# A change to a kernel

A Trainium2 kernel in raw Bass. Each change is traced through the code before it is run; then its result is given, and at the end why.

## The inputs

From the reference program:

~~~python
kernel_name = 'mk_decoder_preln_d1_seqx_r4_5d173c'
~~~

The reference program's inputs, by name, type and shape:

~~~text
x: float32 [8, 512, 256]
ctx_1024: float32 [8, 64, 256]
L0_attn_Wqa: float32 [256, 64]
L0_attn_Wqb: float32 [64, 256]
L0_attn_Wkva: float32 [256, 32]
L0_attn_Wkvb: float32 [32, 128]
L0_attn_Wout: float32 [256, 256]
L0_attn_bout: float32 [256]
L0_xattn_wq: float32 [256, 1024]
L0_xattn_wk: float32 [256, 1024]
L0_xattn_wv: float32 [256, 1024]
L0_xattn_wo: float32 [1024, 256]
L0_xattn_bo: float32 [256]
L0_xattn_w1: float32 [256, 1024]
L0_xattn_b1: float32 [1024]
L0_xattn_w2: float32 [1024, 256]
L0_xattn_b2: float32 [256]
L0_xattn_ln1_g: float32 [256]
L0_xattn_ln1_b: float32 [256]
L0_xattn_ln2_g: float32 [256]
L0_xattn_ln2_b: float32 [256]
L0_ffn_W1: float32 [1024, 256]
L0_ffn_b1: float32 [1024]
L0_ffn_W2: float32 [256, 1024]
L0_ffn_b2: float32 [256]
~~~

## The kernel

This version passes the check below. Parts that the changes do not touch are left out, as marked.

~~~python
from collections import namedtuple
from contextlib import ExitStack
import numpy as np
import concourse.bass as bass
from concourse import mybir
F32 = mybir.dt.float32
F32R = mybir.dt.float32r
BF16 = mybir.dt.bfloat16
ALU = mybir.AluOpType
ACT = mybir.ActivationFunctionType
AX_X = mybir.AxisListType.X
P = 128
B = 8
S = 512
# ... lines 15 to 23 left out
R = QL + KVL
# ... lines 25 to 27 left out
XT = XI // P
# ... lines 29 to 37 left out
MROWS = 3
# ... lines 39 to 64 left out
def project_phase(nc, a, scr):
    with ExitStack() as ctx:
# ... lines 67 to 70 left out
        def sem(name):
            return ctx.enter_context(nc.semaphore("p1_" + name))
# ... lines 73 to 96 left out
        low = sb("low", [R, 2, S], F32)
# ... lines 98 to 193 left out
        def _(dve):
# ... lines 195 to 216 left out
            for src, n in ((wq, E), (wq_swap, E), (wk, KW), (wk_swap, KW)):
# ... lines 218 to 220 left out
                last = nc.vector.tensor_tensor(wl[:, at:at + n], src[:, :], wh[:, at:at + n].bitcast(F32), ALU.subtract)
# ... lines 222 to 234 left out
            def normalise(k):
                dve.wait_ge(rstd_ready, 1)
                dve.sem_inc(rstd_ready, -1)
                for t in range(TT):
                    last = nc.vector.tensor_scalar(xn[:, k, t, :], x[:, k, t, :], mv[:, k, t, 0:1],
                                                   rstd[:, k, t:t + 1], ALU.subtract, ALU.mult)
                last.then_inc(xn_ready, 1)
                nc.vector.engine_nop().then_inc(x_free, 1)
            def low_part(k):
                dve.wait_ge(low_ready, 1)
                dve.sem_inc(low_ready, -1)
                nc.vector.tensor_tensor(lowl[:, k, :], low[:, k, :], lowh[:, k, :].bitcast(F32), ALU.subtract).then_inc(low_parts, 1)
            def pair(ahead):
                for step in range(RING + 3):
# ... lines 249 to 256 left out
                    if 2 <= step < RING + 2:
# ... lines 258 to 261 left out
                        nc.vector.tensor_tensor(rem[0:rows, n], rot[0:rows, n], part[0][0:rows, n],
                                                ALU.subtract).then_inc(rem_ready, 1)
                    if step >= 3:
# ... lines 265 to 268 left out
                        nc.vector.tensor_tensor(part[2][0:rows, n], rem[0:rows, n], part[1][0:rows, n],
                                                ALU.subtract).then_inc(parts_ready, 1)
# ... lines 271 to 309 left out
        def _(act):
# ... lines 311 to 314 left out
            def transposed(k):
                act.wait_ge(T_ready, 1)
                act.sem_inc(T_ready, -1)
                nc.scalar.activation(xnT[:, k, 0, :], psT[0][:, :], ACT.Copy)
                nc.scalar.activation(xnT[:, k, 1, :], psT[1][:, :], ACT.Copy).then_inc(xnT_ready, 1)
            def low_rank(k):
                act.wait_ge(L_ready, 1)
                act.sem_inc(L_ready, -1)
                nc.scalar.activation(low[:, k, :], low_bank[k][0:R, :], ACT.Copy)
                nc.scalar.activation(lowh[:, k, :], low_bank[k][0:R, :], ACT.Copy).then_inc(low_ready, 1)
            def pair(ahead):
                for step in range(RING + 2):
                    if step < RING:
                        k, u = divmod(step, UNITS)
                        rows = P if u < 2 else KW
                        if u == 0:
# ... lines 331 to 334 left out
                            nc.scalar.activation(v[:, k, :, :, 0:D].rearrange("p g t d -> p t g d"), psV[:, :, :, :],
                                                 ACT.Copy).then_inc(V_free, 1)
# ... lines 337 to 343 left out
                        nc.scalar.activation(part[0][0:rows, step], rot[0:rows, step], ACT.Copy).then_inc(hi_ready, 1)
                    if step == RING and ahead:
                        transposed(1)
                    if step >= 2:
# ... lines 348 to 351 left out
                        nc.scalar.activation(part[1][0:rows, n], rem[0:rows, n], ACT.Copy).then_inc(mid_ready, 1)
# ... lines 353 to 363 left out
        def _(pe):
# ... lines 365 to 379 left out
            def values(k):
                pe.wait_ge(V_free, 1)
                pe.sem_inc(V_free, -1)
                for t in range(TT):
                    last = nc.tensor.matmul(psV[:, t, :, :].rearrange("p g d -> p (g d)"), low[:, k, t * P:(t + 1) * P],
# ... lines 385 to 437 left out
def attend_phase(nc, a, scr, splits, split_sems):
    with ExitStack() as ctx:
# ... lines 440 to 443 left out
        def sem(name):
            return ctx.enter_context(nc.semaphore("p2_" + name))
# ... lines 446 to 463 left out
        stage = [sb(f"stage{i}", [P, SPLIT], F32) for i in range(2)]
# ... lines 465 to 500 left out
        def place(s, turn=True):
            return s + 1 if turn and s >= TURN else s
# ... lines 503 to 599 left out
        def _(pool):
# ... lines 601 to 606 left out
            def split(g):
                rows = mx[:, g * G:(g + 1) * G, :].rearrange("p h t -> p (h t)")
                hi, mid, low = (msplit[:, g, i, :] for i in range(MROWS))
# ... lines 610 to 614 left out
                nc.gpsimd.tensor_tensor(mrem[:, :], rows, hi, ALU.subtract).then_inc(pool_step, 1)
# ... lines 616 to 620 left out
                nc.gpsimd.tensor_tensor(low, mrem[:, :], mid, ALU.subtract).then_inc(split_ready, 1)
# ... lines 622 to 646 left out
        def _(act):
# ... lines 648 to 652 left out
            def out(g):
# ... lines 654 to 657 left out
                nc.scalar.activation(o[:, g % 2, :], psO[:, :], ACT.Copy).then_inc(o_ready, 1)
            def maxima(bank, g):
                act.wait_ge(S_ready, 1)
                act.sem_inc(S_ready, -1)
                nc.scalar.activation(mrows[:, g, :], bank[0:MROWS * NG, 0:P], ACT.Copy).then_inc(exp_done, 1)
                act.drain().then_inc(m_ready, 1)
            def batch(first, has_next):
                for g in range(KVH):
                    turn = g + 1 < KVH or has_next
                    for s, (j, r0, n) in enumerate(SUNITS):
# ... lines 668 to 673 left out
                        nc.scalar.activation(probs[:, g % 2, at:at + n * w], psS[place(s, turn) % SB][:, 0:n * w], ACT.Exp,
# ... lines 675 to 686 left out
        def _(pe):
# ... lines 688 to 732 left out
            WAITED = (KVH - 1) * RING + place(LAST[1]) + 1
            def batch(k, first, has_next):
# ... lines 735 to 744 left out
                for g in range(KVH):
# ... lines 746 to 751 left out
                    for s in range(len(SUNITS)):
                        if turn and s == TURN:
                            maxima(ring(TURN, start), (g + 1) % KVH)
                        score_cols(ring(place(s, turn), start), k, g, s)
                        if rows and s in ROWS_AT:
                            score_rows(*ahead, ROWS_AT.index(s))
                        if s == PV2_AT and (g >= 1 or not first):
                            for j in (2, 3):
                                exps(start - RING + place(LAST[j]) + 1)
                                values(k if g >= 1 else 1 - k, (g - 1) % KVH, j)
                        if s == PV0_AT:
                            exps(start + place(OUT_AT + 1, turn) + 1)
                            values(k, g, 0)
                        if s == PV1_AT:
                            exps(start + place(LAST[1], turn) + 1)
# ... lines 767 to 790 left out
def prepare_phase(nc, a, scr, w, cw):
    with ExitStack() as ctx:
# ... lines 793 to 796 left out
        def sem(name):
            return ctx.enter_context(nc.semaphore("p3_" + name))
# ... lines 799 to 847 left out
        stage = [nh[:, i].bitcast(F32).rearrange("p t n -> p (t n)") for i in range(2)]
# ... lines 849 to 942 left out
        def _(act):
# ... lines 944 to 953 left out
            nc.scalar.activation(w["all_columns"][:, :], psMN[MN_BANKS - 1][:, 0:w["ncols"]], ACT.Copy).then_inc(cols_done, 1)
            act.wait_ge(cols_done, 1)
            act.sem_inc(cols_done, -1)
            for u in units:
# ... lines 958 to 966 left out
                elif u[0] == K_:
# ... lines 968 to 974 left out
                    nc.scalar.activation(k[:, t % 2, cols], tile[:, :], ACT.Copy)
# ... lines 976 to 978 left out
                elif u[0] == V_:
# ... lines 980 to 982 left out
                    nc.scalar.activation(v[:, t % 2, i * S:(i + 1) * S], tile[:, :], ACT.Copy).then_inc(KV_free, 1)
                    if i == 1:
                        act.drain().then_inc(v_ready, 1)
                    if t == 0 and i == 1:
                        act.wait_ge(wo_in, 16)
                        act.sem_inc(wo_in, -16)
                        nc.scalar.activation(woh[:, :, :], wo[:, :, :], ACT.Copy).then_inc(woh_ready, 1)
# ... lines 990 to 992 left out
                elif u[0] == M_:
# ... lines 994 to 997 left out
                    for side in range(2):
                        r = slice(side * XD, (side + 1) * XD)
                        last = nc.scalar.activation(bdh[r, 4 * i:4 * i + 4, r], m[r, :, r], ACT.Copy)
                    last.then_inc(bdh_ready, 1)
                elif u[0] == N_:
# ... lines 1003 to 1011 left out
                    nc.scalar.activation(nh[:, z, 2 * i:2 * i + 2, :].rearrange("p t n -> p (t n)"), tile[:, :],
                                         ACT.Copy).then_inc(nh_ready, 1)
        @block.vector
        def _(dve):
# ... lines 1016 to 1033 left out
            def ternary(tile, i, cc, nn):
# ... lines 1035 to 1041 left out
                nc.vector.scalar_tensor_tensor(out=tern, in0=stage[i], scalar=half[:, 0:1], in1=tern,
                                               op0=ALU.is_gt, op1=ALU.subtract).then_inc(tern_ready, 1)
# ... lines 1044 to 1059 left out
            for t in range(NTILE):
                last = nc.vector.tensor_scalar(cx[:, t, :], cx[:, t, :], mv[:, t, 0:1], rstd[:, t:t + 1], ALU.subtract, ALU.mult)
            last.then_inc(cn_ready, 1)
            for u in units:
                tile = bank[u][0]
                if u[0] == C_:
# ... lines 1066 to 1068 left out
                    nc.vector.tensor_tensor(cnl[:, c, :], cnT[:, c, :], cnh[:, c, :].bitcast(F32), ALU.subtract
# ... lines 1070 to 1074 left out
                elif u[0] == T_:
                    _, i, q = u
                    if i == 0 and q == 0:
# ... lines 1078 to 1080 left out
                        nc.vector.tensor_tensor(wol[:, :, :], wo[:, :, :], woh[:, :, :].bitcast(F32), ALU.subtract).then_inc(wo_parts, 1)
# ... lines 1082 to 1088 left out
                elif u[0] == M_:
# ... lines 1090 to 1093 left out
                    for side in range(2):
                        r = slice(side * XD, (side + 1) * XD)
                        last = nc.vector.tensor_tensor(bdl[r, 4 * i:4 * i + 4, r], m[r, :, r],
                                                       bdh[r, 4 * i:4 * i + 4, r].bitcast(F32), ALU.subtract)
                    last.then_inc(bd_ready, 1)
                    nc.vector.engine_nop().then_inc(MN_free, 1)
                elif u[0] == N_:
# ... lines 1101 to 1104 left out
                    nc.vector.tensor_tensor(nl[:, z, cols, :].rearrange("p t n -> p (t n)"), tile[:, :],
                                            nh[:, z, cols, :].rearrange("p t n -> p (t n)").bitcast(F32), ALU.subtract
# ... lines 1107 to 1170 left out
                                dst, src = tile[:, (y * 2 + c) * P:(y * 2 + c + 1) * P], raw[:, c, (2 * q + y) * P:(2 * q + y + 1) * P]
                            last = nc.tensor.transpose(dst, src, ident[:, :])
                    last.then_inc(ternT_ready, 1)
                elif u[0] == M_:
                    _, t, z, i = u
                    if (z, i) == (0, 0):
                        pe.wait_ge(kn_ready, 1)
                        pe.sem_inc(kn_ready, -1)
                        pe.wait_ge(v_ready, 1)
                        pe.sem_inc(v_ready, -1)
                    rows = slice(z * CTX, (z + 1) * CTX)
                    for y in range(4):
                        cols = slice((4 * i + y) * P, (4 * i + y + 1) * P)
                        last = nc.tensor.matmul(tile[:, y * P:(y + 1) * P], v[rows, t % 2, cols], k[rows, t % 2, cols],
                                                start=True, stop=True)
                    last.then_inc(M_ready, 1)
                elif u[0] == N_:
                    _, t, z, i = u
                    if (t, z, i) == (0, 0, 0):
                        pe.wait_ge(wo_parts, 1)
                        pe.sem_inc(wo_parts, -1)
                    if i % 2 == 0:
                        pe.wait_ge(bd_ready, 1)
                        pe.sem_inc(bd_ready, -1)
                    for y in range(2):
                        x = 2 * i + y
                        dst = tile[:, y * E:(y + 1) * E]
                        nc.tensor.matmul(dst, bdh[:, x, :], woh[:, x, :], start=True, stop=False)
                        nc.tensor.matmul(dst, bdh[:, x, :], wol[:, x, :], start=False, stop=False)
                        last = nc.tensor.matmul(dst, bdl[:, x, :], woh[:, x, :], start=False, stop=True)
                    last.then_inc(N_ready, 1)
            pe.wait_ge(KV_free, KV_BANKS)
            pe.sem_inc(KV_free, -KV_BANKS)
            pe.wait_ge(MN_free, MN_BANKS)
            pe.sem_inc(MN_free, -MN_BANKS)
def mix_phase(nc, a, scr, w, out):
    with ExitStack() as ctx:
        def sb(name, shape, dt):
            return ctx.enter_context(nc.sbuf_tensor("p4_" + name, shape, dt))
        def ps(name, shape):
            return ctx.enter_context(nc.psum_tensor("p4_" + name, shape, F32))
        def sem(name):
            return ctx.enter_context(nc.semaphore("p4_" + name))
        LAG = 3
        SQ = 4
        Q, M, X, T = "query", "mlp", "cross", "ternary"
        Stage = namedtuple("Stage", "name kind first pair")
        QUERY, TERNARY = Stage("query", Q, 0, 0), Stage("ternary", T, 0, 1)
        MLP, CROSS = Stage("mlp", M, 2, 0), Stage("cross", X, 1, 1)
        LAST_CROSS = Stage("last cross", X, 2, 0)
        MLP_6, MLP_7 = Stage("mlp 6", M, 1, 1), Stage("mlp 7", M, 0, 0)
        TERNARY_6, TERNARY_7 = Stage("ternary 6", T, 2, 1), Stage("ternary 7", T, 1, 0)
        ROUND_0, ROUND_1, ROUND = (QUERY, CROSS), (QUERY, MLP, CROSS), (QUERY, TERNARY, MLP, CROSS)
# ... lines 1224 to 1230 stand in the diff
        eps = sb("eps", [P, TT], F32)
        mhalf = sb("mhalf", [P, TT], F32)
        biases = sb("biases", [P, 4, E], F32)
        select = sb("select", [P, XT, 32], F32)
        signs = sb("signs", [P, 4], F32)
        minus = signs[:, 0:1]
        o = sb("o", [P, C, S], F32)
        oh, ol = sb("oh", [P, C, S], F32R), sb("ol", [P, C, S], F32R)
        xin = sb("xin", [P, TT, E], F32)
        x1 = sb("x1", [P, TT, E], F32)
        q0 = sb("q0", [P, TT, E], F32)
        z = sb("z", [P, TT, E], F32)
        base = sb("base", [P, TT, E], F32)
        x1b = sb("x1b", [P, TT, E], F32)
        x2 = sb("x2", [P, TT, E], F32)
        stats = sb("stats", [P, TT, 6], F32)
        mv1, mv2, mv3 = (sb(f"mv{i}", [P, TT, 2], F32) for i in (1, 2, 3))
        var1, var2, var3 = (sb(f"var{i}", [P, TT], F32) for i in (1, 2, 3))
        rstd1, rstd2, rstd3 = (sb(f"rstd{i}", [P, TT], F32) for i in (1, 2, 3))
        both1 = sb("both1", [P, TT], F32)
        feat = sb("feat", [P, C, S], F32)
        fh, fl = sb("fh", [P, C, S], F32R), sb("fl", [P, C, S], F32R)
        bh, bl = sb("bh", [P, C, S], F32R), sb("bl", [P, C, S], F32R)
        th, tl = sb("th", [P, C, S], F32R), sb("tl", [P, C, S], F32R)
        q = sb("q", [P, XT, S], F32)
        sq = sb("sq", [P, SQ, S], F32)
        h = sb("h", [P, LAG, S], F32)
        hh, hl = sb("hh", [P, LAG, S], F32R), sb("hl", [P, LAG, S], F32R)
        nw = [sb(f"n{i}", [P, XT, E], F32R) for i in range(2)]
        n2 = sb("n2", [P, P], F32)
        rh, rs = sb("rh", [P, P], F32R), sb("rs", [P, S], F32R)
        psG = [ps(f"psG{i}", [P, S]) for i in range(LAG)]
        psY = [ps(f"psY{i}", [P, S]) for i in range(4)]
        psT = ps("psT", [P, S])
        sums = psY[2 * S_PAIR]
        const_in = sem("const_in")
        bias_in = sem("bias_in")
        consts = sem("consts")
        xb_ready = sem("xb_ready")
        x2_go = sem("x2_go")
        x2b_ready = sem("x2b_ready")
        act_go = sem("act_go")
        pool_go = sem("pool_go")
        o_in = sem("o_in")
        x_in = sem("x_in")
        ox_free = sem("ox_free")
        n_in = sem("n_in")
        n_free = sem("n_free")
        out_ready = sem("out_ready")
        out_done = sem("out_done")
        step = sem("step")
        pool_step = sem("pool_step")
        o_parts = sem("o_parts")
        var1_ready, var2_ready, var3_ready = (sem(f"var{i}_ready") for i in (1, 2, 3))
        rs1_ready, rs2_ready, rs3_ready = (sem(f"rs{i}_ready") for i in (1, 2, 3))
        q0_ready = sem("q0_ready")
        T_free = sem("T_free")
        x1b_ready = sem("x1b_ready")
        q0b_ready = sem("q0b_ready")
        cross_added = sem("cross_added")
        base_ready = sem("base_ready")
        z_ready = sem("z_ready")
        T_ready = sem("T_ready")
        z_done = sem("z_done")
        z_parts = sem("z_parts")
        q_ready = sem("q_ready")
        sq_ready = sem("sq_ready")
        sq_free = sem("sq_free")
        n2_ready = sem("n2_ready")
        norm_ready = sem("norm_ready")
# ... lines 1301 to 1308 stand in the diff
        attn_ready = sem("attn_ready")
        mlp_ready = sem("mlp_ready")
        cross_ready = sem("cross_ready")
        ffn_ready = sem("ffn_ready")
        pair_free = [sem(f"pair_free{i}") for i in range(2)]
        bias_rows = ("L0_attn_bout", "L0_xattn_bo", "L0_xattn_b2", "L0_ffn_b2")
        BOUT, BO, B2, FB2 = range(4)
        block = ctx.enter_context(nc.Block())
        @block.sync
        def _(sp):
            def load_o(b):
                for c in range(C):
                    heads = slice(c * H // C, (c + 1) * H // C)
                    sp.dma_start(o[:, c, :], scr["o"][b].rearrange("g (r x) t -> (g r) x t", r=G)[heads, 0:D, :]).then_inc(o_in, 16)
                    sp.dma_start(ol[:, c, :].bitcast(F32), scr["rden"][b, heads, :].unsqueeze(1).broadcast_to([H // C, D, S])
                                 ).then_inc(o_in, 16)
            def load_x(b):
                sp.dma_start(xin[:, :, :], a["x"][b].rearrange("(t p) f -> p t f", p=P)).then_inc(x_in, 16)
            def load_n(b):
                for i in range(2):
                    sp.dma_start(nw[i][:, :, :].rearrange("p t n -> p (t n)").bitcast(F32), scr["n"][b, i]).then_inc(n_in, 16)
            def store(b, rows):
                sp.wait_ge(out_ready, 1)
                sp.sem_inc(out_ready, -1)
                sp.dma_start(out[b].rearrange("(t p) f -> p t f", p=P), rows[:, :, :]).then_inc(out_done, 16)
            def next_n(b):
                sp.wait_ge(n_free, 1)
                sp.sem_inc(n_free, -1)
                load_n(b)
            def next_o(b):
                sp.wait_ge(ox_free, 1)
                sp.sem_inc(ox_free, -1)
                load_o(b)
                load_x(b)
            load_o(0)
            load_x(0)
            sp.dma_start(ident[:, :], a["ident"]).then_inc(const_in, 16)
            for i, name in enumerate(bias_rows):
                sp.dma_start(biases[:, i, :], a[name].unsqueeze(0).broadcast_to([P, E])).then_inc(bias_in, 16)
            sp.dma_start(select[:, :, :].rearrange("p (i t) n -> p i (t n)", i=2), a["selectors"][XT:XT + 2].rearrange("i p m -> p i m")
                         ).then_inc(const_in, 16)
            sp.dma_start(signs[:, :], a["selectors"][XT + 2, :, 0:4]).then_inc(const_in, 16)
            load_n(0)
            next_o(1)
            next_o(2)
            next_n(1)
            next_o(3)
            with sp.Fori(2, B - 2) as b:
                next_n(b)
                store(b - 2, x2)
                next_o(b + 2)
            next_n(B - 2)
            store(B - 4, x2)
            next_n(B - 1)
            store(B - 3, x2)
            store(B - 2, x2)
            store(B - 1, xin)
            sp.wait_ge(out_done, 2 * 16)
        @block.gpsimd
        def _(pool):
            def then(*args):
                nc.gpsimd.tensor_tensor(*args).then_inc(pool_step, 1)
                pool.wait_ge(pool_step, 1)
                pool.sem_inc(pool_step, -1)
            def rsqrt(mv, var, rstd, var_ready, rs_ready):
                pool.wait_ge(var_ready, 1)
                pool.sem_inc(var_ready, -1)
                then(var[:, :], mv[:, :, 1], eps[:, :], ALU.add)
                nc.gpsimd.tensor_tensor(rstd[:, :], var[:, :], mhalf[:, :], ALU.pow).then_inc(rs_ready, 1)
            def rsqrt_twice():
                pool.wait_ge(var1_ready, 1)
                pool.sem_inc(var1_ready, -1)
                then(var1[:, :], mv1[:, :, 1], eps[:, :], ALU.add)
                then(rstd1[:, :], var1[:, :], mhalf[:, :], ALU.pow)
                then(var1[:, :], rstd1[:, :], rstd1[:, :], ALU.mult)
                then(var1[:, :], var1[:, :], mv1[:, :, 1], ALU.mult)
                then(var1[:, :], var1[:, :], eps[:, :], ALU.add)
                then(var1[:, :], var1[:, :], mhalf[:, :], ALU.pow)
                nc.gpsimd.tensor_tensor(both1[:, :], var1[:, :], rstd1[:, :], ALU.mult).then_inc(rs1_ready, 1)
            def biased(dst, src, bias):
                return nc.gpsimd.tensor_tensor(dst[:, :, :], src[:, :, :], biases[:, bias, :].unsqueeze(1).broadcast_to([P, TT, E]), ALU.add)
            def rows_in():
# ... lines 1391 to 1400 stand in the diff
                pool.sem_inc(x2_go, -1)
                biased(rows, rows, FB2).then_inc(x2b_ready, 1)
            def cross_rows(dst):
                pool.wait_ge(cross_added, 1)
                pool.sem_inc(cross_added, -1)
                nc.gpsimd.tensor_tensor(dst[:, :, :], q0[:, :, :], x1b[:, :, :], ALU.add).then_inc(base_ready, 1)
                rsqrt(mv2, var2, rstd2, var2_ready, rs2_ready)
            def q0_rows():
                pool.wait_ge(q0_ready, 1)
# ... lines 1410 to 1441 stand in the diff
            pool.wait_ge(bias_in, 16 * 4)
            pool.sem_inc(bias_in, -(16 * 4))
            rows_in()
            pool.wait_ge(pool_go, 1)
            pool.sem_inc(pool_go, -1)
            rsqrt_twice()
            round_0()
            round_1()
            with pool.Fori(2, B - 1):
                round_()
            last_round()
        @block.scalar
        def _(act):
            def gelu(bias, s, m):
                act.wait_ge(g_ready, 1)
                act.sem_inc(g_ready, -1)
                nc.scalar.activation(h[:, s, :], psG[s][:, :], ACT.Gelu, bias=bias[:, m:m + 1])
                nc.scalar.activation(hh[:, s, :], psG[s][:, :], ACT.Gelu, bias=bias[:, m:m + 1]).then_inc(h_ready, 1)
            def norms():
                act.wait_ge(n2_ready, 1)
                act.sem_inc(n2_ready, -1)
                nc.scalar.activation(n2[:, :], sums[:, 0:P], ACT.Sqrt).then_inc(norm_ready, 1)
            def affine(hi, g, b, c):
                act.wait_ge(T_ready, 1)
                act.sem_inc(T_ready, -1)
                nc.scalar.activation(feat[:, c, :], psT[:, :], ACT.Identity, bias=b[:, c:c + 1], scale=g[:, c:c + 1])
                nc.scalar.activation(hi[:, c, :], psT[:, :], ACT.Identity, bias=b[:, c:c + 1], scale=g[:, c:c + 1]).then_inc(z_done, 1)
                act.drain().then_inc(T_free, 1)
            def plain(hi, c):
                act.wait_ge(T_ready, 1)
                act.sem_inc(T_ready, -1)
                nc.scalar.activation(hi[:, c, :], psT[:, :], ACT.Copy).then_inc(z_done, 1)
            def query(m):
                act.wait_ge(q_ready, 1)
                act.sem_inc(q_ready, -1)
                s = place(QUERY, m)
                nc.scalar.activation(q[:, m, :], psG[s][:, :], ACT.Copy)
                if m >= SQ and m % 2 == 0:
                    act.wait_ge(sq_free, 1)
                    act.sem_inc(sq_free, -1)
                nc.scalar.activation(sq[:, m % SQ, :], psG[s][:, :], ACT.Square).then_inc(sq_ready, 1)
            def cross(stage, m):
# ... lines 1484 to 1490 stand in the diff
                norms()
                for m in range(XT):
                    cross(CROSS, m)
                    if m == 5:
                        affine(fh, w["ln1_g"], w["ln1_b"], 0)
                    if m == 7:
                        affine(fh, w["ln1_g"], w["ln1_b"], 1)
            def round_1():
                for m in range(XT):
                    query(m)
                    if m == 4:
                        affine(bh, w["ln2_g"], w["ln2_b"], 0)
                    if m == 6:
                        affine(bh, w["ln2_g"], w["ln2_b"], 1)
                mlp(True)
                for m in range(XT):
                    cross(CROSS, m)
            def queries_and_ternary():
                for m in range(XT):
                    query(m)
                    if m == 2:
                        plain(th, 0)
                    if m == 4:
                        plain(th, 1)
                for m in range(XT):
                    gelu(w["fb1"], place(TERNARY, m), m)
                    if m == 0:
                        norms()
                    if m == 1:
                        affine(bh, w["ln2_g"], w["ln2_b"], 0)
                    if m == 3:
                        affine(bh, w["ln2_g"], w["ln2_b"], 1)
            def mlp(second):
                for m in range(XT):
                    gelu(w["b1"], place(MLP, m), m)
                    if m == 1 and second:
                        norms()
                    if m == 6:
                        affine(fh, w["ln1_g"], w["ln1_b"], 0)
                    if m == 7:
                        affine(fh, w["ln1_g"], w["ln1_b"], 1)
            def round_():
                queries_and_ternary()
                mlp(False)
                for m in range(XT):
                    cross(CROSS, m)
            def last_round():
                queries_and_ternary()
                for m in range(XT):
                    cross(LAST_CROSS, m)
                for m in range(XT):
                    gelu(w["b1"], place(MLP_6, m), m)
                    if m in (4, 6):
                        affine(th, w["ln2_g"], w["ln2_b"], (4, 6).index(m))
                for m in range(XT):
                    gelu(w["b1"], place(MLP_7, m), m)
                    if m in (4, 6):
                        plain(bh, (4, 6).index(m))
                for m in range(XT):
                    gelu(w["fb1"], place(TERNARY_6, m), m)
                    if m in (5, 7):
                        plain(th, (5, 7).index(m))
                for m in range(XT):
                    gelu(w["fb1"], place(TERNARY_7, m), m)
# ... lines 1555 to 1564 left out
        def _(dve):
# ... lines 1566 to 1576 left out
            def o_low():
                nc.vector.tensor_tensor(ol[:, :, :], o[:, :, :], oh[:, :, :].bitcast(F32), ALU.subtract).then_inc(o_parts, 1)
# ... lines 1579 to 1597 left out
            def normalise(dst, src, mv, rstd, tiles):
                for t in tiles:
                    last = nc.vector.tensor_scalar(dst[:, t, :], src[:, t, :], mv[:, t, 0:1], rstd[:, t:t + 1],
                                                   ALU.subtract, ALU.mult)
                return last
            def affine_low(lo, hi, c):
                dve.wait_ge(z_done, 1)
                dve.sem_inc(z_done, -1)
                nc.vector.tensor_tensor(lo[:, c, :], feat[:, c, :], hi[:, c, :].bitcast(F32), ALU.subtract).then_inc(z_parts, 1)
            def plain_low(lo, hi, c):
                dve.wait_ge(z_done, 1)
                dve.sem_inc(z_done, -1)
                nc.vector.tensor_tensor(lo[:, c, :], psT[:, :], hi[:, c, :].bitcast(F32), ALU.subtract).then_inc(z_parts, 1)
                nc.vector.engine_nop().then_inc(T_free, 1)
            def hidden(s):
                dve.wait_ge(h_ready, 1)
                dve.sem_inc(h_ready, -1)
                nc.vector.tensor_tensor(hl[:, s, :], h[:, s, :], hh[:, s, :].bitcast(F32), ALU.subtract).then_inc(h_parts, 1)
# ... lines 1616 to 1632 left out
            def scaled_low(s):
                dve.wait_ge(qh_dve, 1)
                dve.sem_inc(qh_dve, -1)
                nc.vector.tensor_tensor(hl[:, s, :], h[:, s, :], hh[:, s, :].bitcast(F32), ALU.subtract).then_inc(qn_dve, 1)
# ... lines 1637 to 1643 left out
                nc.vector.engine_nop().then_inc(pair_free[stage.pair], 1)
            def x2_rows(stage):
                dve.wait_ge(out_done, 16)
                dve.sem_inc(out_done, -16)
                mlp_rows(stage, x2, base)
            def z3(src):
                dve.wait_ge(rs3_ready, 1)
                dve.sem_inc(rs3_ready, -1)
                normalise(z, src, mv3, rstd3, range(TT)).then_inc(z_ready, 1)
                nc.vector.engine_nop().then_inc(x2_go, 1)
            def attention_added(first):
                if not first:
                    dve.wait_ge(x1b_ready, 1)
                    dve.sem_inc(x1b_ready, -1)
                dve.wait_ge(xb_ready, 1)
                dve.sem_inc(xb_ready, -1)
                dve.wait_ge(attn_ready, 1)
                dve.sem_inc(attn_ready, -1)
                stepped(add_rows(x1, A_PAIR, xin))
                nc.vector.engine_nop().then_inc(pair_free[A_PAIR], 1)
                nc.vector.engine_nop().then_inc(ox_free, 1)
                moments_of(x1, mv1, var1_ready)
            def z1():
                dve.wait_ge(rs1_ready, 1)
                dve.sem_inc(rs1_ready, -1)
                normalise(z, x1, mv1, both1, range(TT)).then_inc(z_ready, 1)
            def q0_rows(first):
                if not first:
                    dve.wait_ge(base_ready, 1)
                    dve.sem_inc(base_ready, -1)
                normalise(q0, x1, mv1, rstd1, range(TT)).then_inc(q0_ready, 1)
            def cross_rows(stage):
                dve.wait_ge(q0b_ready, 1)
                dve.sem_inc(q0b_ready, -1)
                dve.wait_ge(cross_ready, 1)
                dve.sem_inc(cross_ready, -1)
                stepped(add_rows(q0, stage.pair, q0))
                nc.vector.engine_nop().then_inc(pair_free[stage.pair], 1)
                nc.vector.engine_nop().then_inc(n_free, 1)
                nc.vector.engine_nop().then_inc(cross_added, 1)
                moments_of(q0, mv2, var2_ready)
            def z2():
                dve.wait_ge(rs2_ready, 1)
                dve.sem_inc(rs2_ready, -1)
                normalise(z, q0, mv2, rstd2, range(TT)).then_inc(z_ready, 1)
            def output_rows(stage, rows):
                dve.wait_ge(x2b_ready, 1)
                dve.sem_inc(x2b_ready, -1)
                dve.wait_ge(ffn_ready, 1)
                dve.sem_inc(ffn_ready, -1)
                stepped(add_rows(rows, stage.pair, rows))
                nc.vector.engine_nop().then_inc(pair_free[stage.pair], 1)
                nc.vector.engine_nop().then_inc(out_ready, 1)
# ... lines 1697 to 1703 stand in the diff
                prepare_o()
                inverses()
                norm_blocks()
                attention_added(False)
                for m in range(XT):
                    cross(CROSS, m)
                    if m == 3:
                        z1()
                    if m == 6:
                        affine_low(fl, fh, 0)
                    if m == 7:
                        affine_low(fl, fh, 1)
            def round_1():
                prepare_o()
                cross_rows(CROSS)
                z2()
                for c in range(C):
                    affine_low(bl, bh, c)
                q0_rows(False)
                for m in range(XT):
                    hidden(place(MLP, m))
                    if m == 1:
                        inverses()
                        norm_blocks()
                    mlp(m)
                for m in range(XT):
                    cross(CROSS, m)
            def queries_and_ternary(more):
                x2_rows(MLP)
                moments_of(x2, mv3, var3_ready)
                z3(x2)
                cross_rows(CROSS)
                for c in range(C):
                    plain_low(tl, th, c)
                z2()
                for m in range(XT):
                    hidden(place(TERNARY, m))
                    if more and m < C:
                        divide(m)
                    if m == 2:
                        affine_low(bl, bh, 0)
                    if m == 3:
                        inverses()
                    if m == 4:
                        norm_blocks()
                    if m == 5:
                        affine_low(bl, bh, 1)
                        if more:
                            o_high()
                    if more and m == 6:
                        o_low()
                    if m == 7:
                        q0_rows(False)
# ... lines 1757 to 1765 left out
            def round_():
                queries_and_ternary(True)
                for m in range(XT):
                    hidden(place(MLP, m))
# ... lines 1770 to 1772 left out
                for m in range(XT):
                    cross(CROSS, m)
            def last_round():
                queries_and_ternary(False)
                for m in range(XT):
                    cross(LAST_CROSS, m)
                output_rows(TERNARY, x2)
                for m in range(XT):
                    hidden(place(MLP_6, m))
                    if m == 1:
                        cross_rows(LAST_CROSS)
# ... lines 1784 to 1789 left out
                for m in range(XT):
                    hidden(place(MLP_7, m))
# ... lines 1792 to 1799 left out
                for m in range(XT):
                    hidden(place(TERNARY_6, m))
# ... lines 1802 to 1808 left out
                for m in range(XT):
                    hidden(place(TERNARY_7, m))
# ... lines 1811 to 1833 left out
        def _(pe):
# ... lines 1835 to 1861 left out
                pe.wait_ge(T_free, 1)
                pe.sem_inc(T_free, -1)
                transpose_rows(0)
            def z_second():
                pe.wait_ge(T_free, 1)
                pe.sem_inc(T_free, -1)
                transpose_rows(1)
            def z_split():
                pe.wait_ge(z_parts, C)
                pe.sem_inc(z_parts, -C)
            def attention_rows():
                pe.wait_ge(o_parts, 1)
                pe.sem_inc(o_parts, -1)
                open_rows(A_PAIR)
                for k in range(C):
                    last = rows_of(A_PAIR, oh[:, k, :], ol[:, k, :], *w["wout"], k, k == C - 1)
                last.then_inc(attn_ready, 1)
            def head_sums(j):
                if j == 0:
                    open_rows(S_PAIR)
                for t in (2 * j, 2 * j + 1):
                    for b in range(TB):
                        last = nc.tensor.matmul(sums[32 * b:32 * b + 32, 0:P], select[:, t, :], sq[:, t % SQ, b * P:(b + 1) * P],
                                                start=(t == 0), stop=(t == XT - 1))
                if 2 * j + SQ < XT:
                    last.then_inc(sq_free, 1)
                if j == XT // 2 - 1:
                    last.then_inc(n2_ready, 1)
            def begin(stage, m):
                s = place(stage, m)
                if stage.kind == Q:
                    tile_of(s, fh, fl, *w["wq"], m, q_ready)
                elif stage.kind == M:
                    tile_of(s, *((th, tl) if stage is MLP_7 else (bh, bl)), *w["w1"], m, g_ready)
                elif stage.kind == T:
                    tile_of(s, *((bh, bl) if stage is TERNARY_6 else (th, tl)), w["t1"], None, m, g_ready)
                else:
                    if m == 0:
                        pe.wait_ge(rn_ready, 1)
                        pe.sem_inc(rn_ready, -1)
                    nc.tensor.matmul(psG[s][:, :], w["spread_sel"][:, m, :], rs[:, :], start=True, stop=True).then_inc(s_ready, 1)
            def finish(stage, m):
                s = place(stage, m)
                if stage.kind == Q:
                    pe.wait_ge(sq_ready, 1)
                    pe.sem_inc(sq_ready, -1)
                    if m % 2 == 1:
                        head_sums(m // 2)
                elif stage.kind == M:
                    pe.wait_ge(h_parts, 1)
                    pe.sem_inc(h_parts, -1)
                    if m == 0:
                        open_rows(stage.pair)
                    last = rows_of(stage.pair, hh[:, s, :], hl[:, s, :], *w["w2"], m, m == XT - 1)
# ... lines 1916 to 1927 stand in the diff
                        open_rows(stage.pair)
                    last = rows_of(stage.pair, hh[:, s, :], hl[:, s, :], nw[0], nw[1], m, m == XT - 1)
                    if m == XT - 1:
                        last.then_inc(cross_ready, 1)
                else:
                    pe.wait_ge(h_parts, 1)
                    pe.sem_inc(h_parts, -1)
                    if m == 0:
                        open_rows(stage.pair)
                    last = rows_of(stage.pair, hh[:, s, :], hl[:, s, :], w["t2"], None, m, m == XT - 1)
                    if m == XT - 1:
                        last.then_inc(ffn_ready, 1)
            BEGUN = {("query", 2): 0, ("query", 4): 1, ("ternary", 1): 0, ("ternary", 3): 1,
                     ("ternary 6", 5): 0, ("ternary 6", 7): 1}
            BEGUN_1 = {("query", 4): 0, ("query", 6): 1}
            FINISHED = {("mlp", 3): 0, ("mlp", 5): 1, ("mlp 6", 2): 0, ("mlp 6", 4): 1, ("mlp 7", 2): 0, ("mlp 7", 4): 1}
            FINISHED_0 = {("cross", 3): 0, ("cross", 5): 1}
            def transposes(at, key):
                if key in at:
                    if at[key] == 0:
                        z_first()
                    else:
                        z_second()
            def round_(stages, held, begun, finished, drain):
                def close():
                    stage, m = held.pop(0)
                    finish(stage, m)
                    if stage is MLP and m == 0:
                        attention_rows()
                    transposes(finished, (stage.name, m))
                for stage in stages:
                    if stage is CROSS and len(stages) == len(ROUND_0):
                        attention_rows()
                    for m in range(XT):
                        while any(place(*tile) == place(stage, m) for tile in held):
                            close()
                        if m == 0 and stage.kind != X:
                            z_split()
                        begin(stage, m)
                        held.append((stage, m))
                        transposes(begun, (stage.name, m))
                while len(held) > (0 if drain else LAG):
                    close()
            HELD = [(CROSS, m) for m in range(XT - LAG, XT)]
            for i in range(2):
                pe.sem_inc(pair_free[i], 1)
            pe.sem_inc(T_free, 1)
            pe.wait_ge(consts, 1)
            pe.sem_inc(consts, -1)
            attention_rows()
            z_first()
            z_second()
            round_(ROUND_0, [], {}, FINISHED_0, True)
# ... lines 1981 to 2034 left out
def weight_splitter(nc, pool, stage, stage_in, hi_done, lo_done, splits):
# ... lines 2036 to 2042 left out
    def weight(i):
# ... lines 2044 to 2056 left out
        nc.gpsimd.tensor_tensor(lo, staged(i), hi.bitcast(F32), ALU.subtract).then_inc(lo_done, 1)
# ... lines 2058 to 2082 left out
~~~

## The check

Each version is built for the chip and then run in the instruction-level simulator with its race detector on. The run must end, and the outputs must be finite and agree with the reference within bounds. A version can fail by a data race, a semaphore race, a deadlock, NaN or inf, wrong values, a read of memory that it has not written, or a refusal by the build. The simulator fills memory that was never written with NaN and refuses most reads of bytes that still belong to an earlier tile. The race detector takes semaphore waits and drains, with what follows from them, as order. Queue order serves between TensorE's matmuls and transposes, except in the row-tile case below; on another engine it does not order a compute instruction's write after an earlier compute instruction's read, whatever the distance. It also counts as data races, when nothing orders them, two engines on one PSUM bank and 32-partition quadrant, reads included; two matmuls from different row tiles of one tiling mode into one bank and quadrant; and two Pool instructions in which different Q7 cores both read or both write the same 16 partitions, the cores being counted from each operand's start partition. A wait on an engine's compute instruction covers its earlier compute instructions. Most reads of SBUF or PSUM bytes last written under another tensor's name are refused, padding included.

## Change 1, to the kernel above

~~~diff
--- before.py
+++ after.py
@@ -1224,7 +1224,6 @@
         LAST_ROUND = (QUERY, TERNARY, LAST_CROSS, MLP_6, MLP_7, TERNARY_6, TERNARY_7)
         S_PAIR, A_PAIR = 0, 1
         TB = P // 32
-        POOL_FROM = 3
         def place(stage, m):
             return (stage.first + m) % LAG
         ident = sb("ident", [P, P], F32)
@@ -1301,8 +1300,8 @@
         rn_ready = sem("rn_ready")
         s_ready = sem("s_ready")
         qn_ready = sem("qn_ready")
-        qh_dve, qh_pool = sem("qh_dve"), sem("qh_pool")
-        qn_dve, qn_pool = sem("qn_dve"), sem("qn_pool")
+        qh_dve = sem("qh_dve")
+        qn_dve = sem("qn_dve")
         g_ready = sem("g_ready")
         h_ready = sem("h_ready")
         h_parts = sem("h_parts")
@@ -1391,10 +1390,6 @@
                 pool.wait_ge(x_in, 16)
                 pool.sem_inc(x_in, -16)
                 biased(xin, xin, BOUT).then_inc(xb_ready, 1)
-            def low(s):
-                pool.wait_ge(qh_pool, 1)
-                pool.sem_inc(qh_pool, -1)
-                nc.gpsimd.tensor_tensor(hl[:, s, :], h[:, s, :], hh[:, s, :].bitcast(F32), ALU.subtract).then_inc(qn_pool, 1)
             def x2_rows(rows):
                 rsqrt(mv3, var3, rstd3, var3_ready, rs3_ready)
                 pool.wait_ge(x2_go, 1)
@@ -1410,32 +1405,27 @@
                 pool.sem_inc(q0_ready, -1)
                 biased(q0, q0, BO).then_inc(q0b_ready, 1)
                 biased(x1b, x1, B2).then_inc(x1b_ready, 1)
-            def lows(stage):
-                for m in range(POOL_FROM, XT):
-                    low(place(stage, m))
             def round_0():
                 rows_in()
                 q0_rows()
                 rsqrt_twice()
-                lows(CROSS)
             def round_1():
                 rows_in()
                 cross_rows(base)
                 q0_rows()
                 rsqrt_twice()
-                lows(CROSS)
             def round_():
                 x2_rows(x2)
                 cross_rows(base)
                 rows_in()
                 q0_rows()
                 rsqrt_twice()
-                lows(CROSS)
             def last_round():
                 x2_rows(x2)
                 cross_rows(base)
                 q0_rows()
-                lows(LAST_CROSS)
+                pool.wait_ge(x1b_ready, 1)
+                pool.sem_inc(x1b_ready, -1)
                 cross_rows(xin)
                 x2_rows(x2)
                 x2_rows(xin)
@@ -1484,7 +1474,7 @@
                 act.wait_ge(qn_ready, 1)
                 act.sem_inc(qn_ready, -1)
                 s = place(stage, m)
-                nc.scalar.activation(hh[:, s, :], h[:, s, :], ACT.Copy).then_inc(qh_dve if m < POOL_FROM else qh_pool, 1)
+                nc.scalar.activation(hh[:, s, :], h[:, s, :], ACT.Copy).then_inc(qh_dve, 1)
             def round_0():
                 for m in range(XT):
                     query(m)
@@ -1697,7 +1687,9 @@
             def cross(stage, m):
                 s = place(stage, m)
                 scaled(s, m)
-                if m < POOL_FROM:
+                if m >= 1:
+                    scaled_low(place(stage, m - 1))
+                if m == XT - 1:
                     scaled_low(s)
             def round_0():
                 q0_rows(True)
@@ -1916,12 +1908,8 @@
                     if m == XT - 1:
                         last.then_inc(mlp_ready, 1)
                 elif stage.kind == X:
-                    if m < POOL_FROM:
-                        pe.wait_ge(qn_dve, 1)
-                        pe.sem_inc(qn_dve, -1)
-                    else:
-                        pe.wait_ge(qn_pool, 1)
-                        pe.sem_inc(qn_pool, -1)
+                    pe.wait_ge(qn_dve, 1)
+                    pe.sem_inc(qn_dve, -1)
                     if m == 0:
                         pe.wait_ge(n_in, 32)
                         pe.sem_inc(n_in, -32)
~~~

### Trace

1. Hunks in order.
 - The constant `POOL_FROM` goes.
 - Semaphores `qh_pool` and `qn_pool` go; `qh_dve` and `qn_dve` stay.
 - Pool's `low` and `lows` go, with their calls in `round_0`, `round_1`, `round_` and `last_round`.
 - Pool's `last_round` gains `pool.wait_ge(x1b_ready, 1)` and a decrement, before `cross_rows(xin)`.
 - ACT's `cross` always increments `qh_dve`.
 - DVE's `cross` runs `scaled(m)`, then `scaled_low` of m-1, and at m = 7 also of m itself. (XT is 8: tiles such as "cross" 5 and m == 7 are the last ones named, and the slot chain 2 + 8 ≡ 1 fits.)
 - PE's `finish` for kind X always waits on `qn_dve`.

2. Semaphore counts per cross stage. ACT makes 8 increments of `qh_dve`. DVE makes 8 waits: m = 1..7 cover tiles 0..6, and m = 7 also covers tile 7. DVE makes 8 increments of `qn_dve`, and PE makes 8 waits in `finish`. All balance, so every stage starts at zero again.

3. Can the one-tile delay block PE? `scaled_low(m-1)` now needs `scaled(m)`, which needs the `s_ready` of `begin(m)`. PE holds LAG = 3 tiles. For CROSS the slots are 1, 2, 0, 1, and so on, so `begin(3)` first closes tile 0. By then `begin(1)` and `begin(2)` are issued, so `scaled(1)` and `low(0)` can run. Middle: `begin(6)` closes tile 3, which needs `low(3)`, behind `scaled(4)`, whose `begin(4)` is already issued. Last: tiles 5, 6 and 7 are closed in the drain or by the next stage. `low(5)` follows `scaled(6)`, while `low(6)` and `low(7)` follow `scaled(7)`, and all three begins came earlier. No cycle here.

4. Stage entry. In ROUND_0, query tiles 5, 6 and 7 sit in slots 2, 0 and 1. CROSS 0 wants slot 1, so all three close first. In ROUND, MLP 5, 6 and 7 sit in 1, 2 and 0, and close before CROSS 0, 1 and 2 respectively. Their `h_parts` come from `hidden`, which DVE runs before its cross loop. LAST_CROSS starts at slot 2 after TERNARY tile 7 in slot 1, and `hidden` again comes first. Entry is free of the delay.

5. Do the interleaved transposes in round 0 close a loop? `FINISHED_0` runs `z_first` after closing cross 3 and `z_second` after closing cross 5. DVE runs `cross(3)`, `z1()`, `cross(4)` (which gives `low(3)`), and so on. `z_first` therefore comes after `low(3)` and after `z1`. ACT runs crosses 0..5, then `affine(...,0)`, which needs `z_first`; none of the things `z_first` needs lies behind ACT's cross 5. DVE's `cross(6)` needs `begin(6)`, issued after `z_first`, and `low(5)` from ACT's cross 5. It then does `affine_low(fl, fh, 0)`. ACT's cross 6 follows `scaled(6)`. DVE's `cross(7)` does `scaled(7)`, `low(6)`, `low(7)`; ACT serves crosses 6 and 7 before `affine(...,1)`. `z_second` needs `low(5)` and `T_free`, the latter from the drain in affine 0. All of it moves.

6. `qh_dve` can now reach 2, because ACT may finish m-1 and m before DVE waits for m-1. Can a later increment meet an earlier wait? Both come from ACT's strict FIFO queue, and tile m-1's increment is on the earlier activation. A value of 1 therefore already means m-1 is done; a 2 only means more is done. `qn_dve` has one producer, DVE, and one consumer, PE, in the same tile order. No mixing of producers exists.

7. Slot reuse, `h`, `hh` and `hl` with `s` repeating after three tiles. `scaled(m)` writes h[s], which `scaled_low(m-3)` read on the same DVE queue, and queue order is not enough. The chain is `low(m-3)` → `qn_dve` → `finish(m-3)` → `begin(m)` → `s_ready` → `scaled(m)`. The body of `scaled` is left out; ACT's `qn_ready` and the otherwise unconsumed `s_ready` fit it, and it is unchanged.
 - hl[s]: PE's reads in `finish(m-3)` precede the matmul carrying `s_ready`, and matmuls complete in program order, as the Trainium skill's TensorE page states.
 - hh[s]: ACT writes after `qn_ready`, thus after the same chain.
 - psG[s]: DVE's reads precede its `low` increment, which PE waits on before rewriting.

8. Read after write in `low`: h was written by `scaled` on DVE and hh by ACT. `qn_ready` then `qh_dve` orders both. The intervening `scaled(m)` touches another slot and another bank. The instruction itself is the old `scaled_low`, so no new operand form arises.

9. Which orders did the removed Pool waits give? After `lows`, Pool goes to `x2_rows`, `rows_in` or `cross_rows`. `rows_in` writes xin after `x_in`, whose load follows `ox_free`, after DVE had waited on `xb_ready`. `var3`, `rstd3`, `var2` and `rstd2` are rewritten after `var3_ready` / `var2_ready`, which come from DVE after z3 / z2 had waited on the rs semaphores. `base` is gated by `cross_added`; its earlier reader is on DVE before that. For x1b in rounds 0 to 6, DVE's `attention_added(False)` waits on `x1b_ready`, and a later `cross_added` brings the order back to Pool.

10. In the last round no `attention_added` appears. There x1b is written with `x1b_ready` and read by Pool in `cross_rows(xin)`. `q0b_ready` is on the instruction before, so it does not cover x1b. Formerly `qn_pool` → PE → `cross_ready` → `cross_added` carried it. The added wait on `x1b_ready` replaces this.

11. Is that wait fed exactly once? Pool increments: round_0, round_1, 5 trips of Fori(2, 7), last_round = 8. DVE consumes in round_0, round_1 and 5 rounds = 7 (the calls in `round_` are in left-out lines, but x_in, xb and `rsqrt_twice` need one per trip). The eighth is free for Pool. Could DVE's seventh wait take it, or its decrement be unordered? Pool's `rsqrt_twice` in trip 7's round waits `var1_ready`, produced by `moments_of` after DVE's decrement. So the eighth increment is ordered after it. DVE lines of `last_round` are partly left out; no printed line there waits on `x1b_ready`.

12. Leftover uses of `POOL_FROM`, `qh_pool` or `qn_pool`: every printed use is in the diff. Pool running earlier also cannot double `xb_ready`: the prior `rsqrt_twice` waited for `attention_added`, which consumed it.

13. Weighing: no printed line gives a race, a cycle or an unbalanced count. The riskiest new access is Pool's read of x1b in `cross_rows(xin)`, closed by `pool.wait_ge(x1b_ready, 1)`. Next is the delayed `scaled_low(m-1)`, closed by LAG = 3 tiles being begun before a close. The residual risk lies in left-out DVE lines. The forecast is a pass.

Verdict before the run: it passes the check (chance of passing: 90 in 100).

### Result

The version passed the check. It also gave the right result on a Trainium2 chip.

## Why change 1 passed

A near version failed with a data race:

~~~text
RaceCondition: Single-core race (core 0)
READ(p4_x1b) without proper synchronization with prior op WRITE(p4_x1b) which is Pool instruction #509, but this READ is only synchronized with Pool instructions through #508.
Prior Instruction I-7346 :  PL TensorTensor out=[dt.float32@p4_x1b_set:[[1024, 128], [1, 1024]]] in=[dt.float32@p4_x1_set:[[1024, 128], [1, 1024]], dt.float32@p4_biases_set+512:[[1024, 128], [0, 4], [1, 256]]] op=AluOpType.add  update:S[p4_x1b_ready]++1
[cut]
~~~

From that version to this one (the hunks that bear on the fault; 5 others are left out):

~~~diff
--- before.py
+++ after.py
@@ -1225,5 +1225,4 @@
         S_PAIR, A_PAIR = 0, 1
         TB = P // 32
-        POOL_FROM = XT
         def place(stage, m):
             return (stage.first + m) % LAG
@@ -1411,12 +1406,8 @@
                 biased(q0, q0, BO).then_inc(q0b_ready, 1)
                 biased(x1b, x1, B2).then_inc(x1b_ready, 1)
-            def lows(stage):
-                for m in range(POOL_FROM, XT):
-                    low(place(stage, m))
             def round_0():
                 rows_in()
                 q0_rows()
                 rsqrt_twice()
-                lows(CROSS)
             def round_1():
                 rows_in()
@@ -1431,10 +1421,10 @@
                 q0_rows()
                 rsqrt_twice()
-                lows(CROSS)
             def last_round():
                 x2_rows(x2)
                 cross_rows(base)
                 q0_rows()
-                lows(LAST_CROSS)
+                pool.wait_ge(x1b_ready, 1)
+                pool.sem_inc(x1b_ready, -1)
                 cross_rows(xin)
                 x2_rows(x2)
@@ -1698,5 +1688,7 @@
                 s = place(stage, m)
                 scaled(s, m)
-                if m < POOL_FROM:
+                if m >= 1:
+                    scaled_low(place(stage, m - 1))
+                if m == XT - 1:
                     scaled_low(s)
             def round_0():
~~~

The riskiest place is the last round on Pool. `q0_rows` ends with `biased(x1b, x1, B2).then_inc(x1b_ready, 1)`, and `cross_rows(xin)` then reads `x1b[:, :, :]`. The last round's printed DVE lines show no consumer of that increment, although some lines are left out. In the kernel before change 1 `lows(LAST_CROSS)` protected the read: Pool's `low` follows the x1b write, and its `qn_pool` reaches Pool again through PE's `cross_ready` and DVE's `cross_added`.

In the near version `POOL_FROM = XT` makes `lows` empty. What returns is `q0b_ready` through `cross_added`, and that increment sits on the instruction just before the x1b write. This fits the message: the read is covered through #508, while the write of p4_x1b is #509. That write's bias offset 512 is `biases[:, B2]` (2 × 256). The reader is likely the `tensor_tensor` in `cross_rows(xin)`.

The new `pool.wait_ge(x1b_ready, 1)` covers #509. The rule comes from the check and the message: a wait on an engine's compute instruction covers it and its earlier compute instructions, never a later one, and Pool queue order does not serve.

`cross` on DVE also differs, delaying `scaled_low` by one tile. The 3 tiles of `LAG` keep that free of a cycle. The near version was not run on a chip.

The trace in hindsight. The forecast was right. Step 10 decided it: "`q0b_ready` is on the instruction before, so it does not cover x1b" is exactly the #508 against #509 of the message. Step 11 counted 8 increments against 7 on DVE, leaving one for Pool. One label there is false: "trip 7's round"; `pool.Fori(2, B - 1)` runs values 2 to 6, so the last one is the fifth trip (value 6), which is the seventh round.

Steps 7 and 8 rested on the left-out body of `scaled` and the unseen consumer of `s_ready`. Steps 10 and 11 rested on left-out DVE lines for the absence of other `x1b_ready` waits and for one `attention_added` per trip and in `round_1`, whose printed lines do not show the call either. The pass settles these doubts for the checker, and the right result agrees on the chip.

To carry over. When work is removed from Pool, list which later Pool reads relied on its semaphores for order. Check that a remaining wait lands on the writing instruction itself or a later one, not on the instruction just before it.
